# A change to a kernel

A Trainium2 kernel in raw Bass. Each change is traced through the code before it is run; then its result is given, and at the end why.

## The inputs

From the reference program:

~~~python
kernel_name = 'mk_flamingo_gated_d2_seqx_r8_6de8d7'
~~~

The reference program's inputs, by name, type and shape:

~~~text
x: float32 [16, 128, 256]
ctx_2048: float32 [16, 128, 256]
mask_Bx1x2048_fk1: float32 [16, 1, 256]
g_xattn: float32 [2]
g_ffn: float32 [2]
L0_xattn_time_decay: float32 [256]
L0_xattn_time_first: float32 [256]
L0_ffn_gate_w: float32 [704, 256]
L0_ffn_up_w: float32 [704, 256]
L0_ffn_down_w: float32 [256, 704]
L0_ffn_gate_s: float32 [704]
L0_ffn_up_s: float32 [704]
L0_ffn_down_s: float32 [256]
L1_xattn_Wq: float32 [128, 128]
L1_xattn_bq: float32 [128]
L1_xattn_Wk: float32 [128, 128]
L1_xattn_bk: float32 [128]
L1_xattn_Wv: float32 [128, 128]
L1_xattn_bv: float32 [128]
L1_ffn_Wg: float32 [256, 8]
L1_ffn_W1: float32 [8, 256, 352]
L1_ffn_W3: float32 [8, 256, 352]
L1_ffn_W2: float32 [8, 352, 256]
L1_ffn_sw1: float32 [256, 352]
L1_ffn_sw3: float32 [256, 352]
L1_ffn_sw2: float32 [352, 256]
~~~

## The kernel

This version passes the check below. Parts that the changes do not touch are left out, as marked.

~~~python
from contextlib import ExitStack
import concourse.bass as bass
from concourse import mybir
fp32 = mybir.dt.float32
bf16 = mybir.dt.bfloat16
u32 = mybir.dt.uint32
ALU = mybir.AluOpType
ACT = mybir.ActivationFunctionType
AX = mybir.AxisListType
P = 128
B, C = 16, 256
NG, GB = 4, 4
# ... lines 13 to 15 left out
HEADS, HD = 16, 8
T = 256
# ... lines 18 to 24 left out
STACK = 60
def width(i, n):
    return min(P, n - i * P)
class Chain:
    def __init__(self, eng, sem, start=0):
        self.eng, self.sem, self.start, self.n = eng, sem, start, 0
    def do(self, ins):
        ins.then_inc(self.sem, 1)
        self.n += 1
        return self.n
    def wait(self, n=None):
        self.eng.wait_ge(self.sem, self.start + (self.n if n is None else n))
def flamingo_kernel(nc, x, ctx, mask, g_xattn, g_ffn, time_decay, time_first, gate_wT, up_wT, down_wT,
                    gate_s, up_s, down_s, wqT, bq, wkT, bk, wvT, bv, Wg, W1, W3, W2, sw1, sw3, sw2, out):
    stack_scr = nc.dram_tensor("stack_scr", [B, 2, STACK * HEADS, T], bf16).ap()
    mask_scr = nc.dram_tensor("mask_scr", [9, B, T], bf16).ap()
# ... lines 41 to 46 left out
    with ExitStack() as keep:
# ... lines 48 to 51 left out
        psum = keep.enter_context(nc.psum_tensor("psum", [P, 8 * 512], fp32))
        bank = [psum[:, i * 512:(i + 1) * 512] for i in range(8)]
# ... lines 54 to 70 left out
        maskT = sb("maskT", [P, 2, B])
# ... lines 72 to 93 left out
        def alone(eng):
            eng.sem_inc(s_alone[{nc.sync: "sp", nc.vector: "dve", nc.tensor: "pe", nc.gpsimd: "pool"}[eng]], 1)
        def layer_norm_stats(ch, src, n, stats=stats, mv=mv, veps=veps):
# ... lines 97 to 104 left out
        def layer_norm_steps(ch, src, dst, n, s_var, s_rstd, nth):
            layer_norm_stats(ch, src, n).then_inc(s_var, 1)
            ch.eng.wait_ge(s_rstd, nth)
# ... lines 108 to 114 left out
        def power_step(eng, n, s_var, s_rstd, nth):
            eng.wait_ge(s_var, nth)
            eng.tensor_tensor(rstd[:, 0:n], veps[:, 0:n], neghalf[:, 0:n], ALU.pow).then_inc(s_rstd, 1)
# ... lines 118 to 144 left out
        def dve_turn4(dve, g, h, to):
            dve.wait_ge(m_z4T, 2 * g + h + 1)
            dve.tensor_copy(ZT4[:, h, GT * g:GT * (g + 1)], to).then_inc(m_zt, 1)
        with ExitStack() as part:
            wkv = part.enter_context(ExitStack())
            def sbp(name, shape, dt=fp32):
                return sb(name, shape, dt, part)
# ... lines 152 to 247 left out
            DB = [bank[6], bank[7]]
# ... lines 249 to 329 left out
            def dve_recip(dve, g, h):
                dve.wait_ge(s_den, 2 * g + h + 1)
                dve.reciprocal(DEN[:, h, :], DEN[:, h, :]).then_inc(s_rec, 1)
# ... lines 333 to 400 left out
            HALF_I = INTER - (NI - 1) * P
            HALF_T = GT // 2
            def pe_gu(pe, g, i, sides=(0, 1)):
                for side in sides:
# ... lines 405 to 408 left out
                    to, w = bank[2 * (i % 2) + side], (gw, uw)[side]
# ... lines 410 to 437 left out
            def pe_down(pe, g, j, DB, between=None):
# ... lines 439 to 442 left out
                to = [DB[f][:, j * C:(j + 1) * C] for f in range(2)]
# ... lines 444 to 451 left out
                for f in range(2):
                    rows = slice(HALF_I * f, HALF_I * (f + 1))
# ... lines 454 to 464 left out
            with nc.Block() as block:
                @block.sync
                def _(sp):
                    for primed_sem in at_one:
                        sp.sem_inc(primed_sem, 1)
                    def load_x(g, landed=s_x):
                        sp.dma_start(X[:, bass.ds(GB * g, GB), :], xt[:, bass.ds(GB * g, GB), :]).then_inc(landed, 16)
# ... lines 472 to 476 left out
                    for dst, src in ((wk[:], wkT), (wv[:], wvT)):
                        sp.dma_start(dst, src).then_inc(s_wkv, 16)
                    load_ctx(1)
                    sp.dma_start(mrow[:], mask).then_inc(s_mask, 16)
                    sp.dma_start(mfine[:], mask.rearrange("b (c t) -> (b c) t", t=B * T // P)).then_inc(s_mask, 16)
# ... lines 482 to 490 left out
                    small = [(gs[:, 0:NI - 1], gate_s[0:(NI - 1) * P].rearrange("(i p) -> p i", p=P)),
                             (us[:, 0:NI - 1], up_s[0:(NI - 1) * P].rearrange("(i p) -> p i", p=P)),
                             *[(dst[HALF_I * f:HALF_I * (f + 1), NI - 1:NI], src[(NI - 1) * P:INTER].rearrange("(p a) -> p a", a=1))
                               for dst, src in ((gs, gate_s), (us, up_s)) for f in range(2)],
# ... lines 495 to 497 left out
                    with nc.allow_non_contiguous_dma(reason="small vectors"):
                        for dst, src in small:
                            sp.dma_start(dst, src).then_inc(s_ld, 16)
# ... lines 501 to 503 left out
                    for dst, src in ((wgt[:, :, 0:NE], Wg.rearrange("(h p) e -> p h e", p=P)),
# ... lines 505 to 508 left out
                        sp.dma_start(dst, src).then_inc(s_late, 16)
                    sp.wait_ge(s_mp, 1)
                    sp.dma_start(mask_scr.rearrange("s b (c t) -> (b c) s t", t=B * T // P),
                                 mparts[:, :, :, :].rearrange("p a r t -> p (a r) t")).then_inc(s_mps, 16)
                    sp.wait_ge(s_mps, 16)
                    def mask_rows(side, lo, hi):
                        return stack_scr[:, side, (48 + lo) * HEADS:(48 + hi) * HEADS, :]
                    def same(row, n):
                        return row.unsqueeze(1).broadcast_to([B, n * HEADS, T])
                    def each(part, r):
                        return same(mask_scr[3 * part + r], 1)
                    nil = zeros[0:B, 0:T // 2].bitcast(bf16)
                    rows = [(mask_rows(0, 0, 3), same(mask_scr[0], 3)), (mask_rows(0, 3, 5), same(mask_scr[1], 2)),
# ... lines 522 to 527 left out
                    assert len(rows) == N_ROWS
                    for dst, src in rows:
                        sp.dma_start(dst, src).then_inc(s_mst, 16)
                    sp.wait_ge(s_mst, 16 * N_ROWS)
                @block.scalar
                def _(act):
# ... lines 534 to 537 left out
                    with nc.allow_non_contiguous_dma(reason="small vectors"):
                        for dst, src in chain:
                            act.dma_start(dst, src).then_inc(s_chain, 16)
# ... lines 541 to 566 left out
                    with act.Fori(0, NG - 2) as g:
# ... lines 568 to 571 left out
                def _(pool):
# ... lines 573 to 594 left out
                    pool.tensor_tensor(dw[:, :, :], dw[:, :, :], dsb[:, :].unsqueeze(1).broadcast_to([P, NI, C]),
# ... lines 596 to 599 left out
                    power_step(pool, GB, s_var2, s_rstd2, 1)
                    def pool_group(g, last):
# ... lines 602 to 607 left out
                        power_step(pool, GB, s_var2, s_rstd2, g + 2)
                        if not last:
                            pool_sums(pool, g + 2, 0)
                    with pool.Fori(0, NG - 2) as g:
# ... lines 612 to 647 left out
                def _(dve):
                    ch = Chain(dve, s_dvech)
# ... lines 650 to 661 left out
                    dve.tensor_copy(maskT[:, :, :].rearrange("p h b -> p (h b)"), bank[0][:, 0:2 * B]).then_inc(s_mT2, 1)
# ... lines 663 to 674 left out
                    ch.do(dve.tensor_scalar(wq[:], wq[:], HD ** -0.5, None, ALU.mult))
                    ch.do(dve.tensor_scalar(bqk[:, 0:1], bqk[:, 0:1], HD ** -0.5, None, ALU.mult))
# ... lines 677 to 709 left out
                    with dve.Fori(0, NG - 2) as g:
                        dve_group(Chain(dve, s_dvech, before + CH1 * g), g, False)
                    before += CH1 * (NG - 2)
                    dve_group(Chain(dve, s_dvech, before), NG - 2, True)
# ... lines 714 to 716 left out
            with ExitStack() as att:
                def sbp(name, shape, dt=fp32):
                    return sb(name, shape, dt, att)
                def semp(name):
                    return sem(name, att)
                NS = GB
                HALF = HEADS // 2
                QKA = sbp("QKA", [P, NS, 2, HALF, T], bf16)
                VP = sbp("VP", [P, NS, 2, HEADS, 32])
                MB = sbp("MB", [P, NS, T])
                Z3 = sbp("Z3", [P, T])
                QK = sbp("QK", [P, 2 * T])
                PARTS = sbp("PARTS", [P, 6, T], bf16)
                VF = sbp("VF", [P, 2, P])
                MX = sbp("MX", [P, 2, HEADS, 2])
# ... lines 732 to 738 stand in the diff
                a_qa = [semp(f"a_qa{k}") for k in range(NS)]
                a_mx = [semp(f"a_mx{k}") for k in range(NS)]
                a_dve = semp("a_dve")
                a_pool = semp("a_pool")
                a_var = semp("a_var")
                a_rstd = semp("a_rstd")
                a_z3 = semp("a_z3")
                a_proj = semp("a_proj")
                a_qk = semp("a_qk")
                a_masked = semp("a_masked")
                a_part = semp("a_part")
                a_rest = semp("a_rest")
# ... lines 751 to 754 left out
                a_red = semp("a_red")
                a_mxT = semp("a_mxT")
                a_nm = semp("a_nm")
# ... lines 758 to 763 left out
                a_ya = semp("a_ya")
                a_yo = semp("a_yo")
                a_x3 = semp("a_x3")
                a_mg = semp("a_mg")
                SBK = [bank[0], bank[1]]
                THIRDS = [n % 3 for n in range(HEADS - 1)] + [1]
                SBK3, TBK3 = bank[0:3], bank[3:6]
                def last_use(n):
# ... lines 772 to 778 stand in the diff
                    return g + (k + ahead) // GB, (k + ahead) % GB
                def pe_proj_q(pe, g, k):
                    pe.wait_ge(a_z3, GB * g + k + 1)
                    pe.matmul(MISC[:, 0:T], wq[:], Z3[:], start=True, stop=True).then_inc(a_proj, 1)
                def rows_of(h):
                    lo = 64 * (h // HALF)
                    return slice(lo, lo + STACK), h % HALF
                def head_of(n):
                    return n // 2 + HALF * (n % 2)
                def score(pe, k, n, tt, to):
# ... lines 789 to 798 stand in the diff
                def score_filled(pe, g, k, n):
                    if n == 0:
                        pe.wait_ge(a_qa[k], 32 * (g + 1))
                def score_bank(pe, g, k, n):
                    score_filled(pe, g, k, n)
                    pe.wait_ge(a_red, HEADS * (GB * g + k) + last_use(n) + 1)
                def turned_bank(pe, g, k, i, st, half):
                    b, m = GB * g + k, turned_at(i, st, half)
                    if m == 0:
                        pe.wait_ge(a_mx[k], 32 * (g + 1))
                    if later(HEADS * b + last_use(m) + 1):
                        pe.wait_ge(a_exp, HEADS * b + last_use(m) + 1)
                def pe_scores(pe, g, k, p, SBK):
                    for n in (2 * p, 2 * p + 1):
                        score_filled(pe, g, k, n)
                        if later(HEADS * (GB * g + k) + n - 1):
                            pe.wait_ge(a_red, HEADS * (GB * g + k) + n - 1)
                    for tt in range(2):
                        for n in (2 * p, 2 * p + 1):
                            last = score(pe, k, n, tt, SBK[n % 2])
                            if tt == 1:
                                last.then_inc(a_s, 1)
                def pe_scoresT(pe, g, k, i, st):
                    turned_bank(pe, g, k, i, st, 1)
                    turned_bank(pe, g, k, i, st, 0)
                    score_T(pe, k, i, st, 2)
                    score_T(pe, k, i, st, 0)
                    score_T(pe, k, i, st, 3).then_inc(a_st, 1)
                    score_T(pe, k, i, st, 1).then_inc(a_st, 1)
                def pe_both(pe, to_score, to_turn, p):
                    i, st = p // 2, p % 2
                    for n, half in ((2 * p, 1), (2 * p + 1, 0)):
                        to = SBK3[THIRDS[n]]
                        score_bank(pe, *to_score, n)
                        score(pe, to_score[1], n, 0, to)
                        turned_bank(pe, *to_turn, i, st, half)
                        score_T(pe, to_turn[1], i, st, 2 * half)
                        score(pe, to_score[1], n, 1, to).then_inc(a_s, 1)
                        score_T(pe, to_turn[1], i, st, 2 * half + 1).then_inc(a_st, 1)
                def pe_mxT(pe, g, k):
                    pe.wait_ge(a_red, HEADS * (GB * g + k + 1))
                    pe.transpose(MISC[0:2 * HEADS, 0:P], MX[:, k % 2, :, :].rearrange("p h t -> p (h t)"),
                                 ident[:]).then_inc(a_mxT, 1)
                def pe_pv(pe, g, k, i, st):
                    b = GB * g + k
                    if i == 0 and st == 0:
# ... lines 845 to 856 stand in the diff
                    for tt in range(2):
                        for grp in range(2):
                            last = pe.transpose(MISC[:, (2 * tt + grp) * P:(2 * tt + grp + 1) * P],
                                                AV[:, grp, tt * P:(tt + 1) * P], ident[:])
                    last.then_inc(a_yT, 1)
                def pe_yo(pe, b):
                    pe.wait_ge(a_ya, b + 1)
                    for tt in range(2):
                        last = pe.transpose(MISC[:, tt * P:(tt + 1) * P], YA[:, tt, :], ident[:])
                    last.then_inc(a_yo, 1)
                def dve_stats(dve, ch, b, step):
                    if step == 0:
# ... lines 869 to 874 stand in the diff
                        ch.wait()
                        dve.tensor_scalar(veps[:, 0:1], mv[:, 0:1, 1], EPS, None, ALU.add).then_inc(a_var, 1)
                LN_COUNT = lambda b: 1 if isinstance(b, int) and b < GB else b - 2
                def dve_z3(dve, b):
                    n = b if isinstance(b, int) and b < GB else 0
                    dve.wait_ge(a_rstd, LN_COUNT(b))
                    if later(b):
                        dve.wait_ge(a_proj, b)
                    dve.tensor_scalar(Z3[:], xb(b), mv[:, n, 0:1], rstd[:, n:n + 1], ALU.subtract, ALU.mult).then_inc(a_z3, 1)
                def dve_reduce(dve, g, k, n, SBK=None):
                    b, par = GB * g + k, k % 2
                    if n == 0 and later(b - 1):
                        dve.wait_ge(a_mxT, b - 1)
                    dve.wait_ge(a_s, HEADS * b + n + 1)
# ... lines 889 to 919 stand in the diff
                def part_of(r):
                    return PARTS[:, r:6 - r:5 - 2 * r, :]
                QK2 = QK[:, :].rearrange("p (c t) -> p c t", c=2)
                def act_qk(act, b):
                    act.wait_ge(a_proj, b + 1)
                    if later(b):
                        act.wait_ge(a_rest, 2 * b)
                    act.activation(QK[:, 0:T], MISC[:, 0:T], ACT.Identity, bias=bqk[:, 0:1]).then_inc(a_qk, 1)
# ... lines 928 to 935 left out
                def act_nm(act, b):
# ... lines 937 to 939 left out
                    act.activation(NM[:], MISC[0:2 * HEADS, 0:P], ACT.Copy, scale=-1.0).then_inc(a_nm, 1)
                def act_exp(act, g, k, i, st):
                    b = GB * g + k
                    n = 8 * b + 2 * i + st
                    for half in (1, 0):
                        m = turned_at(i, st, half)
                        act.wait_ge(a_st, HEADS * b + m + 1)
                        if half == 1 and later(n - 3):
                            act.wait_ge(a_pv, n - 3)
                        act.activation(PT[:, i % 2, st, 2 * half:2 * half + 2, :].rearrange("p j t -> p (j t)"),
                                       TBK3[THIRDS[m]], ACT.Exp).then_inc(a_exp, 1)
# ... lines 951 to 953 left out
                def pool_masked(pool, g, k):
                    b = GB * g + k
                    pool.wait_ge(a_cx[k], 16 * (g + 1))
                    if later(b):
                        pool.wait_ge(a_rest, 2 * b)
                    pool.tensor_tensor(QK[:, T:2 * T], KR[:, bass.ds(b, 1), :].rearrange("p b t -> p (b t)"), MB[:, k, :], ALU.mult)
                    pool.wait_ge(a_qk, b + 1)
                    pool.tensor_tensor(QK[:, 0:T], QK[:, 0:T], MB[:, k, :], ALU.mult).then_inc(a_masked, 1)
                def pool_rest(pool, b, r):
                    pool.wait_ge(a_part, 2 * b + r + 1)
                    pool.tensor_tensor(QK2 if r == 0 else part_of(2), QK2, part_of(r), ALU.subtract).then_inc(a_rest, 1)
                def pool_vp(pool, pch, g, k):
                    b = GB * g + k
                    pch.do(pool.tensor_tensor(VF[:, :, :], VR[:, bass.ds(b, 1), :, :].rearrange("p b s c -> p (b s) c"),
                                              bvb[:, :].unsqueeze(1).broadcast_to([P, 2, P]), ALU.add))
# ... lines 969 to 981 stand in the diff
                    if later(b):
                        pool.wait_ge(a_mscr, 16 * b)
                    nil = zeros[0:2 * HEADS, 0:P]
                    for r in range(2):
                        if r > 0:
                            pch.wait()
                        pch.do(pool.tensor_tensor(NP[:, r, :], NM[:], nil, ALU.add))
                        pch.wait()
                        last = pool.tensor_tensor(NM[:] if r == 0 else NP[:, 2, :], NM[:], NP[:, r, :], ALU.subtract)
                        if r == 0:
                            pch.do(last)
# ... lines 993 to 995 left out
                def sp_mask(sp, g, k):
                    sp.dma_start(MB[:, k, :], mask[bass.ds(GB * g + k, 1), :].broadcast_to([P, T])).then_inc(a_cx[k], 16)
                def sp_store(sp, g, k):
                    b = GB * g + k
                    sp.wait_ge(a_rest, 2 * b + 2)
                    alone(sp)
                    to = stack_scr[bass.ds(b, 1), :, 0:6 * P, :].rearrange("o q (r c) t -> (o c) q r t", c=P)
                    for side, block, parts in ((0, 0, (0, 3)), (1, 0, (3, 6)), (0, 3, (0, 2)), (1, 3, (4, 6)),
                                               (0, 5, (0, 1)), (1, 5, (5, 6))):
                        lo, hi = parts
                        dst, src = to[:, side, block:block + hi - lo, :], PARTS[:, lo:hi, :]
                        sp.dma_start(dst, src).then_inc(a_scr, 16)
                def sp_fill(sp, g, k):
                    b = GB * g + k
                    sp.wait_ge(a_scr, 16 * N_STORE * (b + 1))
                    alone(sp)
                    if later(b - 3):
                        sp.wait_ge(a_s, HEADS * (b - 1) + 1)
                        alone(sp)
                    scr = stack_scr[bass.ds(b, 1), :, :, :].rearrange("o q (r f h) t -> f (o r) q (h t)", f=2, h=HALF)
                    for half in range(2):
                        sp.dma_start(QKA[64 * half:64 * half + STACK, k, :, :, :].rearrange("p q h t -> p q (h t)"),
                                     scr[half]).then_inc(a_qa[k], 16)
                def sp_max_store(sp, g, k):
                    b = GB * g + k
                    sp.wait_ge(a_np, b + 1)
                    alone(sp)
                    sp.dma_start(max_scr[k % 2].rearrange("r p c -> p r c"), NP[:, :, :]).then_inc(a_mscr, 16)
                def sp_max_fill(sp, g, k):
                    sp.wait_ge(a_mscr, 16 * (GB * g + k + 1))
                    alone(sp)
                    for half in range(2):
                        lo = 64 * half + STACK - 3
                        sp.dma_start(QKA[lo:lo + 3, k, 0, :, :],
                                     max_scr[k % 2, :, HEADS * half:HEADS * (half + 1), :].rearrange("r (h t) c -> r h (t c)", t=2))\
# ... lines 1031 to 1053 stand in the diff
                DB = [bank[2], bank[3]]
                G3 = NG - 1
                LN4, TURN4 = 3, 9
                with nc.Block() as block:
                    @block.sync
                    def _(sp):
                        for k in range(GB):
                            sp_mask(sp, 0, k)
                        for b in range(AHEAD_V):
                            sp_store(sp, 0, b)
                            sp_fill(sp, 0, b)
                            if b == 0:
                                sp.wait_ge(a_masked, 1)
                                alone(sp)
# ... lines 1068 to 1070 left out
                        sp_store(sp, 0, AHEAD_V)
                        def sp_batch(g, k):
                            b = GB * g + k
                            if there(b, 3):
                                sp_fill(sp, *at(g, k, 3))
                            if there(b, 1):
                                sp_max_store(sp, *at(g, k, 1))
                            if there(b, 5):
                                sp.wait_ge(a_masked, b + 2)
                                alone(sp)
                                sp_mask(sp, *at(g, k, 5))
                            if there(b, 1):
                                sp_max_fill(sp, *at(g, k, 1))
                            if there(b, 4):
                                sp_store(sp, *at(g, k, 4))
                        for b in range(3):
                            sp_batch(0, b)
                        with sp.Fori(0, NG - 2) as g:
                            for k in range(3, 3 + GB):
                                sp_batch(*at(g, 0, k))
                        for b in range(GB * (NG - 2) + 3, B):
                            sp_batch(*divmod(b, GB))
                    @block.scalar
                    def _(act):
                        act_qk(act, 0)
                        act_part(act, 0, 0)
                        for i in range(NI):
# ... lines 1098 to 1100 left out
                            elif i > 1:
                                act_part(act, i // 2, i % 2)
                            if i in (1, 3):
                                act_qk(act, i // 2 + 1)
                        act_nm(act, 0)
                        act_qk(act, AHEAD_V)
                        act_part(act, AHEAD_V, 0)
                        act_part(act, AHEAD_V, 1)
                        act.wait_ge(s_dn, 1 + 2 * NG)
                        def slot(_, g, k, p):
                            b = GB * g + k
                            if p == 1 and there(b, -1):
                                act_av(act, b - 1)
                            if there(b):
# ... lines 1115 to 1122 stand in the diff
                    @block.gpsimd
                    def _(pool):
                        pch = Chain(pool, a_pool)
                        power_step(pool, GB, a_var, a_rstd, 1)
                        for b in range(AHEAD_V):
                            pool_masked(pool, 0, b)
                            pool_rest(pool, b, 0)
                            pool_rest(pool, b, 1)
# ... lines 1131 to 1140 stand in the diff
                        pool_masked(pool, 0, AHEAD_V)
                        pool_rest(pool, AHEAD_V, 0)
                        pool_rest(pool, AHEAD_V, 1)
                        def slot(pch, g, k, p):
# ... lines 1145 to 1156 stand in the diff
                                pool_vp(pool, pch, *at(g, k, AHEAD_V))
                        turns(pool, slot, pch, a_pool, NP_STEPS + VF_STEPS)
                    @block.tensor
                    def _(pe):
                        def project(b):
                            if b > 0:
                                pe.wait_ge(a_qk, b)
                            pe_proj_q(pe, 0, b)
                        pairs = [(b, p) for b in range(2) for p in range(8)]
                        def pair():
                            b, p = pairs.pop(0)
                            pe_scores(pe, 0, b, p, PRO)
                            if (b, p) == (1, 0):
                                pe.wait_ge(a_qk, AHEAD_V)
                                pe_mxT(pe, 0, 0)
                            if (b, p) == (1, 3):
                                pe.wait_ge(a_nm, 1)
                                pe_proj_q(pe, 0, AHEAD_V)
# ... lines 1175 to 1190 left out
                        pe.wait_ge(a_red, 2 * HEADS)
                        def slot(_, g, k, p):
                            b = GB * g + k
                            i, st = p // 2, p % 2
                            if p == 1 and there(b, -1):
                                pe_pv(pe, *at(g, k, -1), 3, st)
                            if there(b, AHEAD_S):
                                pe_both(pe, at(g, k, AHEAD_S), (g, k), p)
                            elif there(b):
                                pe_scoresT(pe, g, k, i, st)
                            if i > 0 and there(b):
                                pe_pv(pe, g, k, i - 1, st)
# ... lines 1203 to 1220 stand in the diff
                                pe_yT(pe, b - 1)
                            if p == 5 and there(b, -1):
                                pe_yo(pe, b - 1)
                            if tail(b, p) in range(TURN4, TURN4 + 2 * G3):
                                pe_turn4(pe, *divmod(tail(b, p) - TURN4, 2), SBK[(tail(b, p) - TURN4) % 2])
                        turns(pe, slot, None, None, 0)
                    @block.vector
                    def _(dve):
                        fch = Chain(dve, s_dvech, after_wkv[0])
                        ln4 = Chain(dve, m_ln)
                        ch = Chain(dve, a_dve)
                        last_of = layer_norm_stats(ch, xt_tile(0), GB)
                        last_of.then_inc(a_var, 1)
                        dve.tensor_scalar(maskG[:, :, :], maskT[:, :, :], tg[:, 1:2], None, ALU.mult).then_inc(a_mg, 1)
                        dve_z3(dve, 0)
                        def reduces(b, lo, hi):
                            for h in range(lo, hi):
                                dve_reduce(dve, 0, b, h, PRO)
                        dve_z3(dve, 1)
                        for i in range(NI):
# ... lines 1241 to 1244 left out
                            if i in (2, 4):
                                dve_z3(dve, i // 2 + 1)
                        reduces(0, 4, 16)
                        reduces(1, 0, 12)
                        dve_x2(dve, G3, DB)
                        reduces(1, 12, 16)
# ... lines 1251 to 1270 stand in the diff
                                dve_y(dve, ch, b - 1)
                            if p == 5 and there(b, -1):
                                dve_x3(dve, b - 1)
                            if tail(b, p) in range(LN4, LN4 + G3):
                                dve_statistics(ln4, tail(b, p) - LN4)
                            if tail(b, p) in range(LN4 + 1, LN4 + 1 + G3):
# ... lines 1277 to 1283 stand in the diff
            def semp(name):
                return sem(name, part)
            at_one = []
            def primed(name):
                at_one.append(semp(name))
                return at_one[-1]
# ... lines 1290 to 1360 left out
            with nc.Block() as block:
                @block.sync
                def _(sp):
                    for primed_sem in at_one:
                        sp.sem_inc(primed_sem, 1)
                    def load_w13(e, s):
                        for dst, src in ((WE1[:, s, :, :], W1), (WE3[:, s, :, :], W3)):
                            sp.dma_start(dst, src[bass.ds(e, 1), :, :].rearrange("e (h p) i -> p (e h) i", p=P))\
                              .then_inc(e_w[s], 16)
                    def load_w2(e, s):
                        sp.dma_start(WE2[:, s, 0:2, :], W2[bass.ds(e, 1), 0:2 * P, :]
                                     .rearrange("e (i p) c -> p (e i) c", p=P)).then_inc(e_w[s], 16)
                        sp.dma_start(WE2[0:EH - 2 * P, s, 2, :], W2[bass.ds(e, 1), 2 * P:EH, :]
                                     .rearrange("e p c -> (e p) c")).then_inc(e_w[s], 16)
                    def load_tokens(e, s):
                        sp.dma_start(XD[:, s, :, :], dispatched[bass.ds(CAP * e, CAP), :]
# ... lines 1377 to 1386 left out
                    with sp.Fori(0, NE // 2 - 1) as e2:
                        for s in range(2):
                            e = 2 * e2 + s
                            sp.wait_ge(e_xT, e + 1)
                            alone(sp)
                            sp.wait_ge(m_id, 2 * (e + 1))
                            alone(sp)
                            load_tokens(e + 2, s)
                            sp.wait_ge(e_gu, NH * e + NH)
                            alone(sp)
                            load_w13(e + 2, s)
                            sp.wait_ge(e_dn, 1 + 2 * (e + 1))
                            alone(sp)
# ... lines 1400 to 1404 left out
                def _(pool):
# ... lines 1406 to 1418 left out
                    for t in range(B):
                        pool.indirect_dma_start(out=dispatched, out_offset=bass.IndirectOffsetOnAxis(ap=flat_u[:, t:t + 1], axis=0),
                                                in_=Z4[:, t, :], in_offset=None).then_inc(m_scat, 16)
                    pool.wait_ge(m_stored, 16 * NG)
                    for e in range(NE):
                        s = e % 2
                        for a in range(2):
                            pool.wait_ge(e_oe, 1 + 2 * e + a + 1)
                            alone(pool)
                            pool.indirect_dma_start(out=out_rows, out_offset=bass.IndirectOffsetOnAxis(ap=to_u[:, e, a:a + 1], axis=0),
                                                    in_=OE[:, s, a, :], in_offset=None, compute_op=ALU.add).then_inc(e_sc[s], 16)
                @block.scalar
                def _(act):
                    def tanh_shared(g, i, first=False):
                        m = width(i, EH)
                        act.wait_ge(m_gu, NH * g + i + 1)
                        if not first:
                            act.wait_ge(m_h, NH * (g - 1) + i + 1)
                        act.activation(TH[0:m, i, :], bank[2 * i][0:m, :], ACT.Tanh, scale=0.5).then_inc(m_th, 1)
                    tanh_shared(0, 0, first=True)
                    tanh_shared(0, 1, first=True)
# ... lines 1440 to 1443 left out
                    tanh_shared(0, 2, first=True)
                    with act.Fori(1, NG) as g:
# ... lines 1446 to 1450 left out
                    def tanh_expert(e, i, first=False):
                        m = width(i, EH)
                        act.wait_ge(e_gu, NH * e + i + 1)
                        if not first:
# ... lines 1455 to 1467 left out
                    for i in range(NH):
                        tanh_expert(0, i, first=True)
# ... lines 1470 to 1479 left out
                def _(pe):
                    def gu_shared(g, i, side, first=False):
                        m = width(i, EH)
                        if not first and side == 0:
                            pe.wait_ge(m_h, NH * (g - 1) + i + 1)
                        for h in range(2):
                            last = pe.matmul(bank[2 * i + side][0:m, :], (wsh1, wsh3)[side][:, h, i * P:i * P + m],
                                             ZT4[:, h, bass.ds(GT * g, GT)], start=(h == 0), stop=(h == 1))
# ... lines 1488 to 1501 left out
                    for side in range(2):
                        gu_shared(0, 0, side, first=True)
                    for h in range(2):
                        pe_turn4(pe, NG - 1, h, bank[6 + h])
                    for side in range(2):
                        gu_shared(0, 1, side, first=True)
# ... lines 1508 to 1513 left out
                    gu_shared(0, 2, 0, first=True)
# ... lines 1515 to 1518 left out
                    gu_shared(0, 2, 1, first=True)
# ... lines 1520 to 1570 left out
                    def step(e2, s, last=False):
# ... lines 1572 to 1735 left out
~~~

## The check

Each version is built for the chip and then run in the instruction-level simulator with its race detector on. The run must end, and the outputs must be finite and agree with the reference within bounds. A version can fail by a data race, a semaphore race, a deadlock, NaN or inf, wrong values, a read of memory that it has not written, or a refusal by the build. The simulator fills memory that was never written with NaN and refuses most reads of bytes that still belong to an earlier tile.

## Change 1, to the kernel above

~~~diff
--- before.py
+++ after.py
@@ -732,7 +732,7 @@
                 NM = sbp("NM", [2 * HEADS, P])
                 NP = sbp("NP", [2 * HEADS, 3, P], bf16)
                 AV = sbp("AV", [P, 2, T])
-                RD = sbp("RD", [P, 2, 4, 4])
+                RD = sbp("RD", [P, 2, HEADS])
                 YA = sbp("YA", [P, 2, P])
                 maskG = sbp("maskG", [P, 2, B])
                 a_cx = [semp(f"a_cx{k}") for k in range(NS)]
@@ -772,7 +772,7 @@
                     return max(m for m in range(-HEADS, n) if THIRDS[m % HEADS] == THIRDS[n])
                 PVB, MISC = bank[6], bank[7]
                 PT = HP[:, :, :].rearrange("p (a s q) (r t) -> p a s (q r) t", a=2, s=2, r=2)
-                AHEAD_S, AHEAD_V, AHEAD_Q = 2, 3, 4
+                AHEAD_S, AHEAD_V, AHEAD_Q, AHEAD_Z = 2, 3, 4, 5
                 def xb(b):
                     return X[:, bass.ds(b, 1), :].rearrange("p b c -> p (b c)")
                 def at(g, k, ahead):
@@ -789,10 +789,14 @@
                     rows, h = rows_of(head_of(n))
                     return pe.matmul(to[:, tt * T:(tt + 1) * T], QKA[rows, k, 0, h, tt * P:(tt + 1) * P],
                                      QKA[rows, k, 1, h, :], start=True, stop=True)
-                def score_T(pe, k, i, st, j):
-                    rows, h = rows_of(4 * j + i)
-                    to = TBK3[THIRDS[turned_at(i, st, j // 2)]]
-                    return pe.matmul(to[:, (j % 2) * T:(j % 2 + 1) * T], QKA[rows, k, 1, h, st * P:(st + 1) * P],
+                def column_of(q, m):
+                    return 2 * ((m // 2) ^ (q % 2)) + m % 2
+                def turned_head(q, m):
+                    return HALF * (m // 2) + 4 * (q // 2) + column_of(q, m)
+                def score_T(pe, k, q, st, m):
+                    rows, h = rows_of(turned_head(q, m))
+                    to = TBK3[THIRDS[turned_at(q, st, m // 2)]]
+                    return pe.matmul(to[:, (m % 2) * T:(m % 2 + 1) * T], QKA[rows, k, 1, h, st * P:(st + 1) * P],
                                      QKA[rows, k, 0, h, :], start=True, stop=True)
                 def turned_at(i, st, half):
                     return 2 * (2 * i + st) + 1 - half
@@ -845,12 +849,13 @@
                         pe.wait_ge(a_vp, b + 1)
                         if later(b):
                             pe.wait_ge(a_av, b)
-                    grp = 0 if i < 3 else 1
+                    grp = i // 2
                     pe.wait_ge(a_exp, HEADS * b + turned_at(i, st, 0) + 1)
-                    for j in range(4):
+                    for m in range(4):
+                        j = column_of(i, m)
                         last = pe.matmul(PVB[32 * j:32 * j + 32, grp * T:(grp + 1) * T],
-                                         VP[:, k, st, 4 * j + i, :], PT[:, i % 2, st, j, :],
-                                         start=(i in (0, 3) and st == 0), stop=(i in (2, 3) and st == 1))
+                                         VP[:, k, st, turned_head(i, m), :], PT[:, i % 2, st, m, :],
+                                         start=(i % 2 == 0 and st == 0), stop=(i % 2 == 1 and st == 1))
                     last.then_inc(a_pv, 1)
                 def pe_yT(pe, b):
                     pe.wait_ge(a_av, b + 1)
@@ -869,6 +874,8 @@
                         ch.do(dve.bn_stats(stats[:, 0, :], xb(b)))
                     elif step == 1:
                         ch.wait()
+                        alone(dve)
+                        dve.wait_ge(a_z3, b)
                         alone(dve)
                         ch.do(dve.bn_aggr(mv[:, 0, :], stats[:, 0, :]))
                     else:
@@ -889,31 +896,23 @@
                     src = SBK[n % 2] if SBK else SBK3[THIRDS[n]]
                     dve.tensor_reduce(MX[:, par, head_of(n), :], src[:, :].rearrange("p (a s) -> p a s", a=2),
                                       axis=AX.X, op=ALU.max).then_inc(a_red, 1)
-                yt = MISC[:, :].rearrange("p (t g c) -> p t g c", t=2, g=2)
+                yt = MISC[:, :].rearrange("p (x r) -> p x r", r=2 * HD)
                 def dve_sums(dve, ch, b):
                     dve.wait_ge(a_yT, b + 1)
-                    den_a = yt[:, :, 0, :].rearrange("p t (j r) -> p t j r", j=4)[:, :, :, 0:27]\
-                        .rearrange("p t j (i r) -> p t j i r", r=9)[:, :, :, :, 8]
-                    den_b = yt[:, :, 1, :].rearrange("p t (j r) -> p t j r", j=4)[:, :, :, 8]
-                    ch.do(dve.reciprocal(RD[:, :, :, 3], den_b))
+                    ch.do(dve.reciprocal(yt[:, :, HD + 1], yt[:, :, HD]))
+                def dve_factors(dve, ch, b):
+                    ch.wait()
+                    ch.do(dve.tensor_tensor(RD[:, :, :], yt[:, :, HD + 1].rearrange("p (a x) -> p a x", a=2),
+                                            maskG[:, :, bass.ds(b, 1)].broadcast_to([P, 2, HEADS]), ALU.mult))
+                def dve_y(dve, ch, b):
+                    ch.wait()
                     for tt in range(2):
-                        ch.do(dve.reciprocal(RD[:, tt, :, 0:3], den_a[:, tt]))
-                def dve_factors(dve, ch, b):
-                    ch.wait()
-                    rd = RD[:, :, :, :].rearrange("p t j i -> p t (j i)")
-                    ch.do(dve.tensor_tensor(rd, rd, maskG[:, :, bass.ds(b, 1)].broadcast_to([P, 2, HEADS]), ALU.mult))
-                def dve_y(dve, ch, b):
-                    ch.wait()
-                    for tt in range(2):
-                        dst = YA[:, tt, :].rearrange("p (j i d) -> p j i d", j=4, i=4)
-                        src = yt[:, tt, 0, :].rearrange("p (j r) -> p j r", j=4)[:, :, 0:27]\
-                            .rearrange("p j (i r) -> p j i r", r=9)[:, :, :, 0:8]
-                        ch.do(dve.tensor_tensor(dst[:, :, 0:3, :], src,
-                                                RD[:, tt, :, 0:3].unsqueeze(3).broadcast_to([P, 4, 3, 8]), ALU.mult))
-                    dst = YA[:, :, :].rearrange("p t (j i d) -> p t j i d", j=4, i=4)[:, :, :, 3, :]
-                    src = yt[:, :, 1, :].rearrange("p t (j r) -> p t j r", j=4)[:, :, :, 0:8]
-                    dve.tensor_tensor(dst, src, RD[:, :, :, 3].unsqueeze(3).broadcast_to([P, 2, 4, 8]), ALU.mult)\
-                        .then_inc(a_ya, 1)
+                        x = slice(HEADS * tt, HEADS * (tt + 1))
+                        last = dve.tensor_tensor(
+                            YA[:, tt, :].rearrange("p (i x d) -> p x i d", i=2, x=HALF),
+                            yt[:, x, 0:HD].rearrange("p (x i) d -> p x i d", i=2),
+                            RD[:, tt, :].rearrange("p (x i) -> p x i", i=2).unsqueeze(3).broadcast_to([P, HALF, 2, HD]), ALU.mult)
+                    last.then_inc(a_ya, 1)
                 def dve_x3(dve, b):
                     dve.wait_ge(a_yo, b + 1)
                     dve.tensor_tensor(xb(b), xb(b), MISC[:, 0:T], ALU.add).then_inc(a_x3, 1)
@@ -969,13 +968,11 @@
                     pch.wait()
                     if later(b - 2):
                         pool.wait_ge(a_s, HEADS * (b - 1) + 5)
-                    for st in range(2):
-                        for i in range(4):
-                            lo = 9 * i if i < 3 else 0
-                            dst = VP[:, k, st, :, :].rearrange("p (j i) c -> p j i c", i=4)[:, :, i, lo:lo + 8]
-                            src = VF[:, st, :].rearrange("p (j i d) -> p j i d", j=4, i=4)[:, :, i, :]
-                            last = pool.tensor_tensor(dst, src, maskT[:, st, bass.ds(b, 1)].unsqueeze(2)
-                                                      .broadcast_to([P, 4, 8]), ALU.mult)
+                    for i in range(2):
+                        heads = slice(HALF * i, HALF * (i + 1))
+                        last = pool.tensor_tensor(VP[:, k, :, heads, 2 * HD * i:2 * HD * i + HD],
+                                                  VF[:, :, :].rearrange("p s (h d) -> p s h d", d=HD)[:, :, heads, :],
+                                                  maskT[:, :, bass.ds(b, 1)].unsqueeze(3).broadcast_to([P, 2, HALF, HD]), ALU.mult)
                     last.then_inc(a_vp, 1)
                 def pool_np(pool, pch, b):
                     pool.wait_ge(a_nm, b + 1)
@@ -1031,23 +1028,26 @@
                           .then_inc(a_mx[k], 16)
                 def tail(b, p):
                     return 8 * (b - (B - 2)) + p if isinstance(b, int) and b >= B - 2 else None
+                def first(b):
+                    return isinstance(b, int) and b == 0
                 def there(b, ahead=0):
                     return not isinstance(b, int) or 0 <= b + ahead < B
+                FIRST_B = 3
                 def turns(eng, slot, ch, sem_, per_batch):
-                    for k in range(GB):
+                    for b in range(FIRST_B):
                         for p in range(8):
-                            slot(ch, 0, k, p)
+                            slot(ch, 0, b, p)
                     after = ch.n if ch else 0
-                    group = lambda g: Chain(eng, sem_, after + per_batch * GB * (g - 1)) if ch else None
-                    with eng.Fori(1, NG - 1) as g:
+                    group = lambda g: Chain(eng, sem_, after + per_batch * GB * g) if ch else None
+                    with eng.Fori(0, NG - 2) as g:
                         ch_g = group(g)
-                        for k in range(GB):
+                        for k in range(FIRST_B, FIRST_B + GB):
                             for p in range(8):
-                                slot(ch_g, g, k, p)
-                    ch_g = group(NG - 1)
-                    for k in range(GB):
+                                slot(ch_g, *at(g, 0, k), p)
+                    ch_g = group(NG - 2)
+                    for b in range(FIRST_B + GB * (NG - 2), B):
                         for p in range(8):
-                            slot(ch_g, NG - 1, k, p)
+                            slot(ch_g, *divmod(b, GB), p)
                     for p in range(8):
                         slot(ch_g, NG, 0, p)
                 PRO = [bank[4], bank[5]]
@@ -1115,8 +1115,10 @@
                                 act_exp(act, g, k, p // 2, p % 2)
                             if p == 0 and there(b, 1):
                                 act_nm(act, b + 1)
-                            if p == 2 and there(b, AHEAD_Q):
-                                act_qk(act, b + AHEAD_Q)
+                            if p == 2 and first(b):
+                                act_qk(act, AHEAD_Q)
+                            if p == 7 and there(b, AHEAD_Z):
+                                act_qk(act, b + AHEAD_Z)
                             if p in (3, 5) and there(b, AHEAD_Q):
                                 act_part(act, b + AHEAD_Q, p // 2 - 1)
                         turns(act, slot, None, None, 0)
@@ -1131,10 +1133,9 @@
                             if b == 0:
                                 pch.do(pool.memset(VP[:, :, :, :, :], 0.0))
                                 pch.wait()
-                                for i in range(4):
-                                    c = 9 * i + 8 if i < 3 else 8
-                                    pch.do(pool.memset(VP[:, :, :, :, :].rearrange("p s a (j i) c -> p (s a) j i c", i=4)[:, :, :, i, c],
-                                                       1.0))
+                                for i in range(2):
+                                    pch.do(pool.memset(VP[:, :, :, HALF * i:HALF * (i + 1), 2 * HD * i + HD]
+                                                       .rearrange("p s a h -> p (s a) h"), 1.0))
                                 pch.wait()
                             pool_vp(pool, pch, 0, b)
                         pool_np(pool, pch, 0)
@@ -1145,12 +1146,16 @@
                             b = GB * g + k
                             if tail(b, p) in range(LN4, LN4 + G3):
                                 pool_power4(pool, tail(b, p) - LN4)
-                            if p == 0 and there(b, AHEAD_Q):
-                                power_step(pool, 1, a_var, a_rstd, LN_COUNT(b + AHEAD_Q))
+                            if p == 0 and first(b):
+                                power_step(pool, 1, a_var, a_rstd, LN_COUNT(AHEAD_Q))
+                            if p == 0 and not first(b) and there(b, AHEAD_Q):
+                                pool_masked(pool, *at(g, k, AHEAD_Q))
                             if p == 1 and there(b, 1):
                                 pool_np(pool, pch, b + 1)
-                            if p == 2 and there(b, AHEAD_Q):
+                            if p == 2 and first(b):
                                 pool_masked(pool, *at(g, k, AHEAD_Q))
+                            if p == 3 and there(b, AHEAD_Z):
+                                power_step(pool, 1, a_var, a_rstd, LN_COUNT(b + AHEAD_Z))
                             if p in (3, 5) and there(b, AHEAD_Q):
                                 pool_rest(pool, b + AHEAD_Q, p // 2 - 1)
                             if p == 7 and there(b, AHEAD_V):
@@ -1203,18 +1208,22 @@
                             elif p == 0 and there(b, -1):
                                 pe_pv(pe, *at(g, k, -1), 3, st)
                             if p == 0 and there(b, 1):
-                                if isinstance(b, int) and b < 2:
-                                    pe.wait_ge(a_qk, AHEAD_V + 1 + b)
+                                if there(b, AHEAD_Q):
+                                    pe.wait_ge(a_qk, b + AHEAD_Q + (0 if first(b) else 1))
                                 else:
                                     pe.wait_ge(a_x3, b - 1)
                                 pe_mxT(pe, *at(g, k, 1))
-                            if p == 1 and there(b, AHEAD_Q):
-                                pe.wait_ge(a_nm, b + 2)
+                            if p == 1 and first(b):
+                                pe.wait_ge(a_nm, 2)
                                 pe_proj_q(pe, *at(g, k, AHEAD_Q))
+                            if p == 6 and there(b, AHEAD_Z):
+                                if first(b):
+                                    pe.wait_ge(a_qk, AHEAD_Z)
+                                else:
+                                    pe.wait_ge(a_x3, b)
+                                pe_proj_q(pe, *at(g, k, AHEAD_Z))
                             if p == 3 and there(b, -1):
-                                if there(b, AHEAD_Q):
-                                    pe.wait_ge(a_qk, b + AHEAD_Q + 1)
-                                elif there(b, 1):
+                                if there(b, 1):
                                     pe.wait_ge(a_nm, b + 2)
                                 else:
                                     pe.wait_ge(a_x3, b - 1)
@@ -1251,20 +1260,25 @@
                         dve.wait_ge(a_mg, 1)
                         def slot(ch, g, k, p):
                             b = GB * g + k
-                            if p == 0 and there(b, AHEAD_Q):
-                                dve_stats(dve, ch, b + AHEAD_Q, 0)
+                            if p == 0 and first(b):
+                                for step in range(3):
+                                    dve_stats(dve, ch, AHEAD_Q, step)
+                            if p == 2 and there(b, AHEAD_Z):
+                                dve_stats(dve, ch, b + AHEAD_Z, 0)
                             if there(b, AHEAD_S):
                                 dve_reduce(dve, *at(g, k, AHEAD_S), 2 * p)
-                            if p == 0 and there(b, AHEAD_Q):
-                                dve_stats(dve, ch, b + AHEAD_Q, 1)
-                            if p == 1 and there(b, AHEAD_Q):
-                                dve_z3(dve, b + AHEAD_Q)
                             if p == 4 and there(b, -1):
                                 dve_factors(dve, ch, b - 1)
+                            if p == 2 and there(b, AHEAD_Z):
+                                dve_stats(dve, ch, b + AHEAD_Z, 1)
+                            if p == 1 and first(b):
+                                dve_z3(dve, AHEAD_Q)
+                            if p == 5 and there(b, AHEAD_Z):
+                                dve_z3(dve, b + AHEAD_Z)
                             if there(b, AHEAD_S):
                                 dve_reduce(dve, *at(g, k, AHEAD_S), 2 * p + 1)
-                            if p == 0 and there(b, AHEAD_Q):
-                                dve_stats(dve, ch, b + AHEAD_Q, 2)
+                            if p == 2 and there(b, AHEAD_Z):
+                                dve_stats(dve, ch, b + AHEAD_Z, 2)
                             if p == 3 and there(b, -1):
                                 dve_sums(dve, ch, b - 1)
                             if p == 4 and there(b, -1):
@@ -1277,7 +1291,7 @@
                                 dve_normalise(dve, tail(b, p) - LN4 - 1)
                             if tail(b, p) in range(TURN4, TURN4 + 2 * G3):
                                 dve_turn4(dve, *divmod(tail(b, p) - TURN4, 2), SBK[(tail(b, p) - TURN4) % 2])
-                        turns(dve, slot, ch, a_dve, 2 + 3 + 1 + 2)
+                        turns(dve, slot, ch, a_dve, 2 + 2)
         with ExitStack() as part:
             def sbp(name, shape, dt=fp32):
                 return sb(name, shape, dt, part)
~~~

### Trace

1. Hunks in order.
- RD becomes [P, 2, 16], the same 32 floats.
- AHEAD_Z = 5 is added.
- score_T takes (q, st, m) through column_of and turned_head.
- pe_pv changes group, output column, VP head, PT index and start/stop.
- dve_stats step 1 gains a wait on a_z3.
- dve_sums, dve_factors and dve_y are rewritten; a reciprocal now writes into MISC (bank 7).
- pool_vp writes VP in two instructions instead of eight.
- turns is split 3 + 2 x 4 + 5 + drain.
- ACT, Pool, PE and DVE slots project Q five batches ahead.
- The VP memsets change, and the DVE chain count becomes 4.

2. Head mapping. With HALF = 8, q=0 and m=0..3 give columns 0,1,2,3 and heads 0,1,10,11. q=1 gives columns 2,3,0,1 and heads 2,3,8,9. q=2 gives 4,5,14,15 and q=3 gives 6,7,12,13. All 16 heads appear once. m//2 selects rows 0 or 64 and also the turned bank, so `score_T(..., 2 * half)` and `2 * half + 1` still land in the bank that act_exp reads. act_exp writes PT at 2*half..2*half+1, which is index m, and pe_pv reads `PT[:, i % 2, st, m, :]`. Consistent.

3. PV accumulation. For grp 0, column 0 takes head 0 (q=0) and head 8 (q=1, m=2); column 2 takes heads 10 and 2. In general, column j of grp holds heads 4grp+j and 8+4grp+j. Could one overwrite the other? VP places heads 0-7 at 0:8 with a one at 8, and heads 8-15 at 16:24 with a one at 24; `pool.memset(VP[:, :, :, :, :], 0.0)` clears the rest, so the sums add zeros. Could the second start clear live bits? PE issues (0,0),(0,1),(1,0),(1,1) and then (2,0). The Trainium skill states under PSUM that first_mm clears bits, not data, over the bank and its quadrants; grp 0 is complete by then. No loss.

4. Unpacking. MISC column (2tt+grp)*128 + 32j + 16*half + c gives x = 16tt + 2(4grp+j) + half. In dve_y, "(x i) d" has x = 4grp+j and i = half, and the YA column is 64i + 8x + d, which is 8 times the head plus d. RD index 2x+i agrees. The denominator sits at c = 8 and the reciprocal goes to c = 9, a transposed zero that was written. Each tensor_tensor has one PSUM input, the PSUM write is fp32, and patterns have at most three free dims, as the replaced [4,3,8] had. pool_vp uses [2,8,8] in SBUF only. VF "(h d)" is the standard order the old "(j i d)" also meant.

5. Can anything touch bank 7 during DVE's new write? PE order in a slot: p=0 mxT, p=3 yT, p=5 yo, p=6 proj. yT(b-1) waits a_nm b+2, so nm(b+1) has been read. sums waits a_yT; factors and y wait the chain; yo waits a_ya. proj(b+5) waits `a_x3, b`, which is x3(b-1). The next mxT waits a_qk of b+AHEAD_Q+1: slot 1 needs 6, and qk(5) comes from slot 0's proj. Slot 11 needs 16, with proj(15) in slot 10. Slots 12-14 wait a_x3 b-1, set by the preceding slot. Slot 0: a_qk 4, mxT(1), a_nm 2, proj(4), a_qk 5, proj(5). Every handover is semaphore-guarded.

6. LN buffers. Could the earlier stats overwrite mv, veps or rstd in use? stats(5) step 1 waits a_z3 5, and z3(4) is at p=1 of slot 0; stats(4) waits 4, and z3(0..3) stand in the prologue. z3 itself waited a_rstd, so the old veps has been read. Pool writes rstd only after a_var, behind the a_z3 wait. Values: stats(4) makes a_var 2 = LN_COUNT(4), and stats(5) makes 3. z3(b+5) waits a_proj b+5, so Z3 has been read by proj(b+4). The stats buffer is protected by step 2's chain wait. Ordered.

7. QK. act_qk(b+5) at ACT p=7 waits a_rest 2(b+5), meaning rest(b+4,1), issued at Pool p=5 of the same slot, so there is no wait on later work. pool_masked(b+4) at p=0 needs a_qk b+5 from the previous ACT slot and a_rest 2(b+4). rest(·,1) itself waits for the ACT parts. act_part's waits are in lines left out; its slots do not move.

8. Could pool_masked at p=0, now ahead of pool_np at p=1, close a cycle? Its mask(b+4) comes from sp_batch(b-1), which first does fill(b+2), waiting on stores of sp_batch(b-2) and on scores of batch b+1 (PE slot b-1, p=0), then max_store(b), waiting a_np from Pool slot b-1, p=1. Nothing there needs Pool slot b. sp_mask's own wait, a_masked b+1, is older still. qk(b+4) needs PE p=6 of slot b-1, which needs z3 and x3 at DVE p=5, which need Pool's power at p=3 of slot b-1, which needs DVE p=2. Every edge points backwards. In slot 0: DVE p=0 steps, Pool power, DVE z3(4) at p=1, PE proj(4), ACT qk(4) at p=2, Pool masked(4) at p=2. It closes.

9. Counts. turns covers batches 0-2, then k=3..6 for g=0,1 (batches 3-10), then 11-15, then the drain with b=16. Loop reach: 10+5 = 15, in range. DVE chain per loop batch: bn_stats, bn_aggr, reciprocal and factors, 4; group offset 16g. dve_y no longer adds to the chain and its last op raises a_ya; the DVE queue is strict FIFO. YA reuse is behind a_yo in dve_x3. Pool's fewer memsets are counted by pch.n.

10. VP reuse. pool_vp(b+3) overwrites the slot of batch b-1 after a_s 16(b+2)+5, PE slot b at p=2, after pe_pv(b-1, 3, ·) at p=0,1; PE matmuls complete in order. The two Pool writes are disjoint and read older, chained data.

11. Weighing. No fault was found. The riskiest access is the reciprocal written into column 9 of MISC beside PE and ACT users of bank 7; `pe.wait_ge(a_x3, b)` before the p=6 projection, with the a_nm wait before yT and the a_ya wait before yo, closes it. Remaining risk lies in omitted lines such as act_av and act_part. The version is expected to pass.

Verdict before the run: it passes the check (chance of passing: 85 in 100).

### Result

The version passed the check. It also gave the right result on a Trainium2 chip.

## Why change 1 passed

A near version failed with a data race:

~~~text
PsumBankConflict: PSUM bank conflict (core 0): PE WRITE(psum) and the earlier Activation READ(psum) both use PSUM bank 7, partitions 0-31, and nothing orders them: the earlier instruction is Activation instruction #118 and engine PE is only synchronized with Activation instructions through #117.
Prior Instruction I-1866 : ACT Activation wait:S[a_rest]>=10 out=[dt.float32@QK_set:[[512, 128], [1, 256]]] in=[dt.float32@psum_set+3584:[[4096, 128], [1, 256]], dt.float32@bqk_set:[[2, 128], [1, 1]], 1, 0] func=ActivationFunctionType.Identity  update:S[a_qk]++1
[cut]
~~~

From that version to this one:

~~~diff
--- before.py
+++ after.py
@@ -900,6 +900,9 @@
                 def dve_sums(dve, ch, b):
                     dve.wait_ge(a_yT, b + 1)
-                    ch.do(dve.tensor_tensor(RD[:, :, :], maskG[:, :, bass.ds(b, 1)].broadcast_to([P, 2, HEADS]),
-                                            yt[:, :, HD].rearrange("p (a x) -> p a x", a=2), ALU.mult))
+                    ch.do(dve.reciprocal(yt[:, :, HD + 1], yt[:, :, HD]))
+                def dve_factors(dve, ch, b):
+                    ch.wait()
+                    ch.do(dve.tensor_tensor(RD[:, :, :], yt[:, :, HD + 1].rearrange("p (a x) -> p a x", a=2),
+                                            maskG[:, :, bass.ds(b, 1)].broadcast_to([P, 2, HEADS]), ALU.mult))
                 def dve_y(dve, ch, b):
                     ch.wait()
@@ -1207,5 +1210,5 @@
                             if p == 0 and there(b, 1):
                                 if there(b, AHEAD_Q):
-                                    pe.wait_ge(a_qk, b + AHEAD_Q)
+                                    pe.wait_ge(a_qk, b + AHEAD_Q + (0 if first(b) else 1))
                                 else:
                                     pe.wait_ge(a_x3, b - 1)
@@ -1265,4 +1268,6 @@
                             if there(b, AHEAD_S):
                                 dve_reduce(dve, *at(g, k, AHEAD_S), 2 * p)
+                            if p == 4 and there(b, -1):
+                                dve_factors(dve, ch, b - 1)
                             if p == 2 and there(b, AHEAD_Z):
                                 dve_stats(dve, ch, b + AHEAD_Z, 1)
@@ -1287,5 +1292,5 @@
                             if tail(b, p) in range(TURN4, TURN4 + 2 * G3):
                                 dve_turn4(dve, *divmod(tail(b, p) - TURN4, 2), SBK[(tail(b, p) - TURN4) % 2])
-                        turns(dve, slot, ch, a_dve, 2 + 1)
+                        turns(dve, slot, ch, a_dve, 2 + 2)
         with ExitStack() as part:
             def sbp(name, shape, dt=fp32):
~~~

The tightest spot is bank 7, MISC, at the start of a slot. In slot b at p=6 PE projects batch b+AHEAD_Z into `MISC[:, 0:T]`. ACT reads it at p=7 through act_qk, and the next PE write is `pe_mxT` at p=0 of slot b+1. That transpose must wait until act_qk has read. Slot 0 also projects batch 4, and batch 5 at its p=6, so slot 1 needs six increments of a_qk, and each slot b from 1 to 11 needs b+5.

`pe.wait_ge(a_qk, b + AHEAD_Q + (0 if first(b) else 1))` gives 4 in slot 0 and 6 in slot 1. The near version wrote `pe.wait_ge(a_qk, b + AHEAD_Q)`, which gives 5 in slot 1 and covers only act_qk(0) to act_qk(4).

The message agrees. The earlier instruction waits `S[a_rest]>=10`, which is 2 x 5, so it is act_qk(5), and it reads 256 columns at psum+3584 = 7 x 512, bank 7. The PE write's id is not printed, but in the printed slot code the first write to bank 7 after the projection of batch 5 is the slot 1 `pe_mxT`, whose 2*HEADS = 32 rows are partitions 0-31; the next one, `pe_yT`, waits a_nm 3, which ACT raises after act_qk(5). PE is ordered through ACT #117, the instruction just before, and not through act_qk(5), so the a_qk wait did not cover it; #117 is likely the last act_exp of batch 0, which `pe_both` waits for at the start of slot 1. The collision rule for one bank and quadrant is in the Trainium skill's PSUM page; the missing order is in the message.

The trace in hindsight. Step 5 decided it: "slot 1 needs 6, and qk(5) comes from slot 0's proj" is exactly the count that the near version lacked. Step 11 ranks the reciprocal's column beside the `a_x3` waits as riskiest, while the near run broke at the `a_qk` wait of `pe_mxT`, which step 5 had already closed. Step 7 rested on the omitted waits of act_part, and step 11 names act_av too; the simulator pass settles those doubts for its checks, and the separate chip run gave the right result.

To carry over. When a projection into a shared PSUM bank moves a batch ahead, recount for the first slots and a middle one how many reader increments the next writer of that bank must wait for.
